# A change to a kernel

A Trainium2 kernel in raw Bass for eight cores. Each change is traced through the code before it is run; then its result is given, and at the end why.

## The inputs

From the reference program:

~~~python
kernel_name = 'mk_recurrent_d1_jaxref_r8_1c3831'
~~~

The reference program's inputs, by name, type and shape, before any split over the cores:

~~~text
L0_attn_x: float32 [32, 256, 128]
L0_attn_rel_pos: float32 [16, 256]
L0_attn_in_proj_w: float32 [384, 128]
L0_attn_in_proj_b: float32 [384]
L0_attn_out_w: float32 [128, 128]
L0_attn_out_b: float32 [128]
L0_attn_w1: float32 [512, 128]
L0_attn_b1: float32 [512]
L0_attn_w2: float32 [128, 512]
L0_attn_b2: float32 [128]
L0_attn_ln1_g: float32 [128]
L0_attn_ln1_b: float32 [128]
L0_attn_ln2_g: float32 [128]
L0_attn_ln2_b: float32 [128]
L0_ffn_W_r: float32 [128, 128]
L0_ffn_W_k: float32 [128, 128]
L0_ffn_W_v: float32 [128, 128]
L0_ffn_mu_r: float32 [128]
L0_ffn_mu_k: float32 [128]
~~~

## The kernel

This version passes the check below. Parts that the changes do not touch are left out, as marked.

~~~python
from contextlib import ExitStack
import numpy as np
import concourse.bass as bass
from concourse import mybir
CORES = 8
ALL_BATCHES, SEQ, EMB, HEADS = 32, 256, 128, 16
BATCHES = ALL_BATCHES // CORES
PAIRS = BATCHES // 2
LAST, LATE = BATCHES - 1, BATCHES - 2
HEAD_DIM = EMB // HEADS
TILE = 128
TT = SEQ // TILE
HIDDEN = 4 * EMB
FT = HIDDEN // TILE
EPS = 1e-5
BOTH_SCALE, BOTH_OFFSET = 1 + EPS, EPS * EPS
MASKED = -1e30
QSCALE = HEAD_DIM ** -0.5
PARTS = 3
STACK = PARTS * (PARTS + 1) // 2 * HEAD_DIM
HALF = HEADS // 2
GROUP = 4
GROUPS = HEADS // GROUP
ALL_GROUPS = BATCHES * GROUPS
SCORES = TILE + SEQ
UNITS = 3
SQUARE = 32
TURN_LAG = 1
VALUE_LAG = 2
CHAIN = 9
THIRD_BY_SCALAR = (0, 3, 5, 8, 9, 10, 13, 14)
WARM_PRODUCTS = 10
C_ID = 0
C_WQ = C_ID + EMB
C_WK_ATT = C_WQ + EMB
C_BQ = C_WK_ATT + EMB
C_BK = C_BQ + 1
C_G1 = C_BK + 1
C_L1 = C_G1 + 1
C_G2 = C_L1 + 1
C_L2 = C_G2 + 1
C_MR = C_L2 + 1
C_MK = C_MR + 1
C_BV = C_MK + 1
C_B1 = C_BV + 1
C_MIX = C_B1 + FT
C_WV_ATT = C_MIX
C_WR = C_WV_ATT + EMB
C_WK = C_WR + EMB
C_WV = C_WK + EMB
C_MLP = C_WV + EMB
C_WO = C_MLP
C_W1 = C_WO + EMB
C_W2 = C_W1 + HIDDEN
C_BO = C_W2 + HIDDEN
C_B2 = C_BO + EMB
C_ALL = C_B2 + EMB
F32 = mybir.dt.float32
BF16 = mybir.dt.bfloat16
ALU = mybir.AluOpType
ACT = mybir.ActivationFunctionType
LOWS = [2] + [1] * (BATCHES - 1)
XH_BANK = ["psP0", "psB2", "psP1", "psP0"]
XN0_BANK = ["psP1", "psO", "psB2", "psO"]
Q_BANK = ["psB0", "psP0", "psB0", "psP1"]
K_BANK = ["psB1", "psA1", "psB1", "psP0"]
V_BANK = ["psB2", "psO"]
MIX_K_BANK = ["psP1", "psP1"]
MIX_R_BANK = ["psP0", "psP1"]
MIX_Y_BANK = ["psP0", "psP1"]
LATE_BANK = {(LAST, "attend"): "psB0", (LAST, "middle"): "psB1", (LATE, "middle"): "psB2"}
BIAS_BANK = "psP1"
LAST_UP_BANK = ["psA0", "psA1", "psB0", "psB2"]
LAST_DOWN_BANK = ["psO", "psB1"]
def group_heads(grp):
    return [grp // 2 * HALF + 2 * j + grp % 2 for j in range(GROUP)]
def head_of(n):
    return n // HEADS, group_heads(n % HEADS // GROUP)[n % GROUP]
def first_step(b):
    return (b + 1) * GROUPS - 1 + VALUE_LAG
def gated_block(nc, x, consts, rel_qk, out):
    parts_dram = nc.dram_tensor("parts_dram", (BATCHES, 2, PARTS, HEAD_DIM, HEADS, SEQ), BF16).ap()
    with ExitStack() as ctx:
        def sb(name, shape, dt=F32):
            return ctx.enter_context(nc.sbuf_tensor(name, shape, dt))
        def sem(name):
            return ctx.enter_context(nc.semaphore(name))
        cst = sb("cst", [128, C_ALL])
        ident = cst[:, C_ID:C_ID + EMB]
        wqs = sb("wqs", [128, EMB])
        bqs = sb("bqs", [128, 1])
        neghalf = sb("neghalf", [128, 2, BATCHES, TT])
        warm = sb("warm", [128, 1])
        idle = sb("idle", [128, 512], BF16)
        relA = sb("relA", [128, HEADS, SEQ])
        xin = sb("xin", [128, BATCHES, TT, EMB])
        stats = sb("stats", [128, BATCHES, TT, 6])
        mv = sb("mv", [128, BATCHES, TT, 2])
        lna = sb("lna", [128, 2, BATCHES, TT])
        rstd = sb("rstd", [128, 2, BATCHES, TT])
        negmean = sb("negmean", [128, BATCHES, TT])
        xn0 = sb("xn0", [128, BATCHES, TT, EMB])
        xh = sb("xh", [128, 2, TT, EMB])
        xn0T = sb("xn0T", [128, BATCHES, SEQ + 1])
        xn1T = sb("xn1T", [128, BATCHES, SEQ])
        rest = sb("rest", [128, 2, 2, SEQ])
        parts = sb("parts", [128, 2, PARTS, 2, SEQ], BF16)
        vst = sb("vst", [128, BATCHES, TT, HEADS, 32])
        dx = sb("dx", [128, 2, SEQ])
        xrT = sb("xrT", [128, 2, SEQ])
        xkT = sb("xkT", [128, 2, SEQ])
        krelu = sb("krelu", [128, 2 * SEQ])
        thr = sb("thr", [128, PAIRS, 2 * SEQ])
        thy = sb("thy", [128, 2 * SEQ])
        gate = sb("gate", [128, BATCHES, SEQ])
        qst = sb("qst", [STACK, BATCHES, HEADS, SEQ], BF16)
        kst = sb("kst", [STACK, BATCHES, HEADS, SEQ], BF16)
        score = sb("score", [128, 2, GROUP, SCORES])
        negmax = sb("negmax", [128, ALL_GROUPS * GROUP, TT])
        prob = sb("prob", [128, 2, UNITS, 512])
        heads = sb("heads", [128, 2, SEQ // SQUARE, 2, 2, HEAD_DIM])
        rsum = sb("rsum", [128, 2, SEQ // SQUARE, 2])
        on = sb("on", [128, SEQ // SQUARE, 2, 2, HEAD_DIM])
        bo = sb("bo", [128, EMB])
        onT = sb("onT", [128, SEQ])
        xb = sb("xb", [128, TT, EMB])
        x1 = sb("x1", [128, 2, TT, EMB])
        x1b = sb("x1b", [128, TT, EMB])
        gated = sb("gated", [128, TT, EMB])
        base = sb("base", [128, 2, TT, EMB])
        stats2 = sb("stats2", [128, TT, 6])
        mv2 = sb("mv2", [128, TT, 2])
        lnb = sb("lnb", [128, 3, TT])
        xh2 = sb("xh2", [128, TT, EMB])
        xmT = sb("xmT", [128, SEQ])
        hT = sb("hT", [128, FT, SEQ])
        gy = sb("gy", [128, TT, EMB])
        yo = sb("yo", [128, 2, TT, EMB])
        bank = {name: ctx.enter_context(nc.psum_tensor(name, [128, 512], F32))
                for name in ("psA0", "psA1", "psB0", "psB1", "psB2", "psO", "psP0", "psP1")}
        s_x = [sem(f"s_xin{b}") for b in range(BATCHES)]
        s_cqk, s_cmix, s_cmlp = sem("s_cqk"), sem("s_cmix"), sem("s_cmlp")
        s_relA = [sem(f"s_relA{h}") for h in range(2)]
        s_wq, s_fill, s_vfill, s_idle = sem("s_wq"), sem("s_fill"), sem("s_vfill"), sem("s_idle")
        s_stats, s_mv, s_lna, s_rstd = sem("s_stats"), sem("s_mv"), sem("s_lna"), sem("s_rstd")
        s_negmean, s_xh = sem("s_negmean"), sem("s_xh")
        s_xn0 = [sem(f"s_xnorm{b}") for b in range(BATCHES)]
        s_xTps, s_xn1T, s_xn0T = sem("s_xTps"), sem("s_xn1T"), sem("s_xn0T")
        s_qps, s_kaps, s_hi_q, s_hi = sem("s_qps"), sem("s_kaps"), sem("s_hi_q"), sem("s_hi")
        s_rest, s_mid = sem("s_rest"), sem("s_mid")
        s_low = [sem(f"s_low{b}") for b in range(BATCHES)]
        s_pout = [sem(f"s_pout{c}") for c in range(PARTS)]
        s_once = [sem(f"s_once{b}") for b in range(BATCHES)]
        s_stack = [sem(f"s_stack{b}") for b in range(BATCHES)]
        s_vps, s_v = sem("s_vps"), sem("s_v")
        s_dx, s_xk, s_xr = sem("s_dx"), sem("s_xk"), sem("s_xr")
        s_kps, s_krelu, s_kact = sem("s_kps"), sem("s_krelu"), sem("s_kact")
        s_rps, s_thr, s_yps, s_y2 = sem("s_rps"), sem("s_thr"), sem("s_yps"), sem("s_y2")
        s_thy, s_gate = sem("s_thy"), sem("s_gate")
        s_sps, s_max, s_turned, s_prob = sem("s_sps"), sem("s_max"), sem("s_turned"), sem("s_prob")
        s_less01, s_less2, s_less3 = sem("s_less01"), sem("s_less2"), sem("s_less3")
        s_pv, s_heads, s_rsum, s_on = sem("s_pv"), sem("s_heads"), sem("s_rsum"), sem("s_on")
        s_onT, s_attps, s_bvps, s_bo = sem("s_onT"), sem("s_attps"), sem("s_bvps"), sem("s_bo")
        s_xb, s_x1, s_st2, s_mv2 = sem("s_xb"), sem("s_x1"), sem("s_st2"), sem("s_mv2")
        s_var2, s_ln2, s_mean2 = sem("s_var2"), sem("s_ln2"), sem("s_mean2")
        s_xh2, s_x1b = sem("s_xh2"), sem("s_x1b")
        s_x2Tps, s_xmT, s_upps = sem("s_x2Tps"), sem("s_xmT"), sem("s_upps")
        s_h, s_hv = sem("s_h"), sem("s_hv")
        s_dnps, s_gy, s_gated, s_base = sem("s_dnps"), sem("s_gy"), sem("s_gated"), sem("s_base")
        s_halves = sem("s_halves")
        s_yo = [sem(f"s_yo{b}") for b in range(BATCHES)]
        s_out = [sem(f"s_out{b}") for b in range(BATCHES)]
        def col(c):
            return cst[:, c:c + 1]
        def spread(c):
            return cst[:, c:c + EMB].unsqueeze(1).to_broadcast([128, TT, EMB])
        def chains(s):
            return [(b, s - first_step(b)) for b in range(BATCHES) if 0 <= s - first_step(b) <= CHAIN]
        def chain_bank(b, job):
            late_bank = LATE_BANK.get((b, job))
            swap = b % 2 ^ (job == "up1")
            return late_bank or f"psP{swap}"
        block = ctx.enter_context(nc.Block())
        @block.sync
        def _(sp):
            xv = x.rearrange("b (t p) e -> b p t e", p=TILE)
            ov = out.rearrange("b (t p) e -> b p t e", p=TILE)
            def load_rel(h):
                heads = slice(h * HALF, (h + 1) * HALF)
                sp.dma_start(relA[:, heads], rel_qk[:, heads]).then_inc(s_relA[h], 16)
            def store_parts(b):
                last_rows = slice(STACK - HEAD_DIM, STACK)
                for c, (made, value) in enumerate(((s_hi, b + 1), (s_mid, 2 * b + 2), (s_low[b], LOWS[b]))):
                    sp.wait_ge(made, value)
                    stored = slice(0, 1) if c == PARTS - 1 else slice(0, 2)
                    sp.dma_start(parts_dram[b, stored, c].rearrange("i d h q -> (d h) i q"),
                                 parts[:, b % 2, c, stored]).then_inc(s_pout[c], 16)
                    if c == 0:
                        sp.dma_start(qst[last_rows, b], parts[:, b % 2, c, 0]).then_inc(s_once[b], 16)
                    if c == PARTS - 1:
                        sp.dma_start(kst[last_rows, b], parts[:, b % 2, c, 1]).then_inc(s_once[b], 16)
            def load_stack(b):
                def rows(c):
                    first = c * PARTS * HEAD_DIM
                    return slice(first, first + (PARTS - c) * HEAD_DIM)
                for c in range(PARTS - 1):
                    sp.wait_ge(s_pout[c], 16 * (b + 1))
                    part = parts_dram[b, 1, c:c + 1].rearrange("c d h q -> c d (h q)")
                    sp.dma_start(kst[rows(c), b], part.to_broadcast(
                        [PARTS - c, HEAD_DIM, HEADS * SEQ])).then_inc(s_stack[b], 16)
                for c in reversed(range(PARTS - 1)):
                    sp.wait_ge(s_pout[PARTS - 1 - c], 16 * (b + 1))
                    sp.dma_start(qst[rows(c), b], parts_dram[b, 0, 0:PARTS - c].rearrange(
                        "c d h q -> (c d) (h q)")).then_inc(s_stack[b], 16)
            def store_out(b):
                sp.wait_ge(s_yo[b], 1)
                sp.dma_start(ov[b], yo[:, b % 2]).then_inc(s_out[b], 16)
            def store_half(b, t):
                sp.wait_ge(s_halves, t + 1)
                sp.dma_start(ov[b, :, t], yo[:, b % 2, t]).then_inc(s_out[b], 16)
            sp.dma_start(xin[:, 0], xv[0]).then_inc(s_x[0], 16)
            sp.dma_start(cst[:, 0:C_MIX], consts[:, 0:C_MIX]).then_inc(s_cqk, 16)
            for b in range(1, BATCHES):
                sp.dma_start(xin[:, b], xv[b]).then_inc(s_x[b], 16)
            sp.dma_start(cst[:, C_MIX:C_MLP], consts[:, C_MIX:C_MLP]).then_inc(s_cmix, 16)
            load_rel(0)
            store_parts(0)
            load_stack(0)
            store_parts(1)
            load_rel(1)
            load_stack(1)
            sp.dma_start(cst[:, C_MLP:C_ALL], consts[:, C_MLP:C_ALL]).then_inc(s_cmlp, 16)
            for b in range(2, BATCHES):
                store_parts(b)
                load_stack(b)
            for b in range(LAST):
                store_out(b)
            for t in range(TT):
                store_half(LAST, t)
            for b in range(BATCHES):
                sp.wait_ge(s_out[b], 16 * TT if b == LAST else 16)
        @block.gpsimd
        def _(pool):
            def power(b0, b1, n):
                pool.wait_ge(s_lna, n)
                nc.gpsimd.tensor_tensor(rstd[:, :, b0:b1], lna[:, :, b0:b1], neghalf[:, :, b0:b1],
                                        ALU.pow).then_inc(s_rstd, 1)
            def norm0(b):
                pool.wait_ge(s_rstd, min(b + 2, 4))
                pool.wait_ge(s_negmean, min(b + 1, 3))
                for t in range(TT):
                    ins = nc.gpsimd.tensor_scalar(xn0[:, b, t], xin[:, b, t], negmean[:, b, t:t + 1],
                                                  rstd[:, 0, b, t:t + 1], ALU.add, ALU.mult)
                ins.then_inc(s_xn0[b], 1)
            def low(b):
                pool.wait_ge(s_mid, 2 * b + 2)
                if b >= 2:
                    pool.wait_ge(s_pout[2], 16 * (b - 1))
                    pool.wait_ge(s_once[b - 2], 16 * 2)
                nc.gpsimd.tensor_tensor(parts[:, b % 2, 2], rest[:, b % 2], parts[:, b % 2, 1],
                                        ALU.subtract).then_inc(s_low[b], 1)
            def differences(p):
                pool.wait_ge(s_xn0T, 2 * p + 2)
                if p:
                    pool.wait_ge(s_xk, p)
                    pool.wait_ge(s_xr, p)
                both = slice(2 * p, 2 * p + 2)
                nc.gpsimd.tensor_tensor(dx[:], xn0T[:, both, 1:SEQ + 1], xn0T[:, both, 0:SEQ],
                                        ALU.subtract).then_inc(s_dx, 1)
            def square(p):
                pool.wait_ge(s_krelu, p + 1)
                nc.gpsimd.tensor_tensor(krelu[:], krelu[:], krelu[:], ALU.mult).then_inc(s_kact, 1)
            def less_max(g):
                pool.wait_ge(s_max, GROUP * g + 2)
                for t, keys in enumerate((slice(0, TILE), slice(TILE, SCORES))):
                    rows = score[:, g % 2, 0:2, keys]
                    top = negmax[:, GROUP * g:GROUP * g + 2, t].unsqueeze(2).to_broadcast(list(rows.shape))
                    ins = nc.gpsimd.tensor_tensor(rows, top, rows, ALU.subtract)
                ins.then_inc(s_less01, 1)
            def residual(b):
                pool.wait_ge(s_bo, 1)
                pool.wait_ge(s_xn0[b], 1)
                if b:
                    pool.wait_ge(s_x1, TT * b)
                bias = bo[:].unsqueeze(1).to_broadcast([128, TT, EMB])
                nc.gpsimd.tensor_tensor(xb[:], xn0[:, b], bias, ALU.add).then_inc(s_xb, 1)
            def power2(b):
                pool.wait_ge(s_var2, b + 1)
                nc.gpsimd.tensor_tensor(lnb[:, 1], lnb[:, 0], neghalf[:, 0, 0], ALU.pow).then_inc(s_ln2, 1)
            def norm2(b):
                nc.gpsimd.tensor_scalar(lnb[:, 2], mv2[:, :, 0], -1.0, 1.0, ALU.mult, ALU.mult).then_inc(s_mean2, 1)
                pool.wait_ge(s_ln2, b + 1)
                pool.wait_ge(s_mean2, b + 1)
                if b:
                    pool.wait_ge(s_x2Tps, b)
                for t in range(TT):
                    ins = nc.gpsimd.tensor_scalar(xh2[:, t], x1[:, b % 2, t], lnb[:, 2, t:t + 1],
                                                  lnb[:, 1, t:t + 1], ALU.add, ALU.mult)
                ins.then_inc(s_xh2, 1)
            def without_down(b):
                pool.wait_ge(s_cmlp, 16)
                nc.gpsimd.tensor_tensor(x1b[:], x1[:, b % 2], spread(C_B2), ALU.add).then_inc(s_x1b, 1)
                pool.wait_ge(s_x1b, b + 1)
                pool.wait_ge(s_gate, b // 2 + 1)
                nc.gpsimd.tensor_tensor(gated[:], x1b[:], gate[:, b].rearrange("p (t e) -> p t e", t=TT),
                                        ALU.mult).then_inc(s_gated, 1)
                pool.wait_ge(s_gated, b + 1)
                nc.gpsimd.tensor_tensor(base[:, b % 2], gated[:], xin[:, b], ALU.add).then_inc(s_base, 1)
            def finish(b):
                pool.wait_ge(s_gy, b + 1)
                pool.wait_ge(s_base, b + 1)
                if b >= 2:
                    pool.wait_ge(s_out[b - 2], 16)
                nc.gpsimd.tensor_tensor(yo[:, b % 2], gy[:], base[:, b % 2], ALU.add).then_inc(s_yo[b], 1)
            nc.gpsimd.memset(neghalf[:], -0.5).then_inc(s_fill, 1)
            nc.gpsimd.memset(xn0T[:, :, 0:1], 0.0).then_inc(s_fill, 1)
            nc.gpsimd.memset(vst[:, 1:BATCHES], 0.0).then_inc(s_fill, 1)
            pool.wait_ge(s_fill, 3)
            pool.wait_ge(s_vfill, 1)
            for i in (1, 0):
                pool.wait_ge(s_lna, 1)
                nc.gpsimd.tensor_tensor(rstd[:, i, 0], lna[:, i, 0], neghalf[:, i, 0], ALU.pow).then_inc(s_rstd, 1)
            for gg in range(2):
                column = vst[:].rearrange("p s t (m g) w -> p (s t m) g w", g=2)[:, :, gg, 16 + 8 * gg:17 + 8 * gg]
                nc.gpsimd.memset(column, 1.0).then_inc(s_fill, 1)
            power(1, 2, 2)
            norm0(1)
            power(2, BATCHES, 3)
            norm0(2)
            norm0(3)
            differences(0)
            low(1)
            low(2)
            for s in range(ALL_GROUPS):
                if s == 2:
                    square(0)
                if s == 7:
                    square(1)
                less_max(s)
                if s == 2:
                    differences(1)
                if s == 3:
                    low(3)
                for b, at in chains(s):
                    if at == 1:
                        residual(b)
                    if at == 3 and b < LATE:
                        power2(b)
                        norm2(b)
                    if at == 6:
                        without_down(b)
                    if at == 8:
                        finish(b)
            power2(LATE)
            residual(LAST)
            finish(LATE - 1)
            power2(LAST)
            without_down(LATE)
            without_down(LAST)
            finish(LATE)
        @block.scalar
        def _(act):
            def turned(b):
                act.wait_ge(s_xTps, 2 * b + 1)
                nc.scalar.activation(xn1T[:, b], bank[XH_BANK[b]][:, 0:SEQ], ACT.Identity, scale=col(C_G1),
                                     bias=col(C_L1)).then_inc(s_xn1T, 1)
            def turned0(b):
                act.wait_ge(s_xTps, 2 * b + 2)
                nc.scalar.activation(xn0T[:, b, 1:SEQ + 1], bank[XN0_BANK[b]][:, 0:SEQ],
                                     ACT.Copy).then_inc(s_xn0T, 1)
            def high(b):
                act.wait_ge(s_qps, b + 1)
                if b >= 2:
                    act.wait_ge(s_pout[0], 16 * (b - 1))
                    act.wait_ge(s_once[b - 2], 16 * 2)
                nc.scalar.activation(parts[:, b % 2, 0, 0], bank[Q_BANK[b]][:, 0:SEQ], ACT.Identity,
                                     bias=bqs[:]).then_inc(s_hi_q, 1)
                act.wait_ge(s_kaps, b + 1)
                nc.scalar.activation(parts[:, b % 2, 0, 1], bank[K_BANK[b]][:, 0:SEQ], ACT.Identity,
                                     bias=col(C_BK)).then_inc(s_hi, 1)
            def middle(b):
                if b >= 2:
                    act.wait_ge(s_pout[1], 16 * (b - 1))
                for i in range(2):
                    act.wait_ge(s_rest, 2 * b + i + 1)
                    nc.scalar.activation(parts[:, b % 2, 1, i], rest[:, b % 2, i], ACT.Copy).then_inc(s_mid, 1)
            def values(p):
                act.wait_ge(s_vps, p + 1)
                dst = vst[:, 2 * p:2 * p + 2].rearrange("p s t h w -> p (s t h w)")
                dst = bass.AP(dst.tensor, dst.offset,
                              [list(dst.ap[0]), [64, 2 * TT * HEADS // 2], [32 + HEAD_DIM, 2], [1, HEAD_DIM]])
                nc.scalar.activation(dst, bank[V_BANK[p]][:].rearrange("p (m g w) -> p m g w", g=2, w=HEAD_DIM),
                                     ACT.Copy).then_inc(s_v, 1)
            def relu_k(p):
                act.wait_ge(s_kps, p + 1)
                if p:
                    act.wait_ge(s_yps, p)
                nc.scalar.activation(krelu[:], bank[MIX_K_BANK[p]][:], ACT.Relu, scale=0.5).then_inc(s_krelu, 1)
            def tanh_r(p):
                act.wait_ge(s_rps, p + 1)
                nc.scalar.activation(thr[:, p], bank[MIX_R_BANK[p]][:], ACT.Tanh, scale=0.5).then_inc(s_thr, 1)
            def tanh_y(p):
                act.wait_ge(s_y2, p + 1)
                if p:
                    act.wait_ge(s_gate, p)
                nc.scalar.activation(thy[:], thr[:, p], ACT.Tanh).then_inc(s_thy, 1)
            def less_max(g, j, done):
                n = GROUP * g + j
                act.wait_ge(s_max, n + 1)
                for t, keys in enumerate((slice(0, TILE), slice(TILE, SCORES))):
                    rows = score[:, g % 2, j, keys]
                    ins = nc.scalar.activation(rows, rows, ACT.Identity, scale=-1.0, bias=negmax[:, n, t:t + 1])
                ins.then_inc(done, 1)
            def exponentiate(g, i):
                act.wait_ge(s_turned, GROUP * g + (2 if i == 0 else GROUP))
                if g >= 2:
                    act.wait_ge(s_pv, g - 1)
                nc.scalar.activation(prob[:, g % 2, i], bank[f"psB{i}"][:], ACT.Exp).then_inc(s_prob, 1)
            def take_middle(b):
                act.wait_ge(s_x2Tps, b + 1)
                if b:
                    act.wait_ge(s_upps, 2 * b)
                nc.scalar.activation(xmT[:], bank[chain_bank(b, "middle")][:, 0:SEQ], ACT.Identity, scale=col(C_G2),
                                     bias=col(C_L2)).then_inc(s_xmT, 1)
            def hidden(b, i):
                act.wait_ge(s_upps, 2 * b + i + 1)
                if b:
                    act.wait_ge(s_dnps, b)
                ps = bank[chain_bank(b, f"up{i}")]
                for j in range(2):
                    k = 2 * i + j
                    ins = nc.scalar.activation(hT[:, k], ps[:, j * SEQ:(j + 1) * SEQ], ACT.Relu, bias=col(C_B1 + k))
                ins.then_inc(s_h, 1)
            act.wait_ge(s_fill, 1)
            nc.scalar.activation(warm[:], neghalf[:, 0, 0, 0:1], ACT.Exp)
            act.wait_ge(s_cqk, 16)
            turned(0)
            act.wait_ge(s_wq, 1)
            high(0)
            turned(1)
            middle(0)
            turned0(0)
            turned0(1)
            high(1)
            turned(2)
            middle(1)
            turned(3)
            high(2)
            turned0(2)
            turned0(3)
            middle(2)
            for s in range(ALL_GROUPS):
                g = s - TURN_LAG
                if s == 0:
                    relu_k(0)
                for b, at in chains(s):
                    if at == 6:
                        hidden(b, 1)
                if g >= 0:
                    exponentiate(g, 0)
                    exponentiate(g, 1)
                if s == 0:
                    tanh_r(0)
                if s == 7:
                    tanh_r(1)
                for b, at in chains(s):
                    if at == 4:
                        take_middle(b)
                if g >= 0:
                    exponentiate(g, 2)
                if s == 0:
                    act.wait_ge(s_fill, 5)
                    values(0)
                    values(1)
                    high(3)
                if s == 1:
                    middle(3)
                if s == 6:
                    tanh_y(0)
                if s == 10:
# ... lines 481 to 503 left out
        def _(dve):
            def token_stats(b):
                dve.wait_ge(s_x[b], 16)
                for t in range(TT):
                    ins = nc.vector.bn_stats(stats[:, b, t], xin[:, b, t])
                ins.then_inc(s_stats, 1)
            def token_means(b):
                dve.wait_ge(s_stats, b + 1)
                for t in range(TT):
                    ins = nc.vector.bn_aggr(mv[:, b, t], stats[:, b, t])
                ins.then_inc(s_mv, 1)
            def norm_args(b0, b1):
                dve.wait_ge(s_mv, b1)
                v = mv[:, b0:b1, :, 1]
                nc.vector.tensor_scalar(lna[:, 1, b0:b1], v, BOTH_SCALE, BOTH_OFFSET, ALU.mult, ALU.add)
                nc.vector.tensor_scalar(lna[:, 0, b0:b1], v, EPS, None, ALU.add).then_inc(s_lna, 1)
                nc.vector.tensor_scalar(negmean[:, b0:b1], mv[:, b0:b1, :, 0], -1.0, None,
                                        ALU.mult).then_inc(s_negmean, 1)
            def norm1(b):
                if b >= 2:
                    dve.wait_ge(s_xTps, 2 * (b - 2) + 1)
                for t in range(TT):
                    ins = nc.vector.tensor_scalar(xh[:, b % 2, t], xin[:, b, t], mv[:, b, t, 0:1],
                                                  rstd[:, 1, b, t:t + 1], ALU.subtract, ALU.mult)
                ins.then_inc(s_xh, 1)
            def remainder(b):
                if b >= 2:
                    dve.wait_ge(s_low[b - 2], LOWS[b - 2])
                dve.wait_ge(s_wq, 1)
                dve.wait_ge(s_hi_q, b + 1)
                nc.vector.scalar_tensor_tensor(out=rest[:, b % 2, 0], in0=bank[Q_BANK[b]][:, 0:SEQ], scalar=bqs[:],
                                               in1=parts[:, b % 2, 0, 0], op0=ALU.add,
                                               op1=ALU.subtract).then_inc(s_rest, 1)
                dve.wait_ge(s_hi, b + 1)
                nc.vector.scalar_tensor_tensor(out=rest[:, b % 2, 1], in0=bank[K_BANK[b]][:, 0:SEQ], scalar=col(C_BK),
                                               in1=parts[:, b % 2, 0, 1], op0=ALU.add,
                                               op1=ALU.subtract).then_inc(s_rest, 1)
            def mix(p, dst, c, done, used):
                both = slice(2 * p, 2 * p + 2)
                dve.wait_ge(s_dx, p + 1)
                if p:
                    dve.wait_ge(used, p)
                nc.vector.scalar_tensor_tensor(out=dst[:], in0=dx[:], scalar=col(c), in1=xn0T[:, both, 0:SEQ],
                                               op0=ALU.mult, op1=ALU.add).then_inc(done, 1)
            def product(p):
                dve.wait_ge(s_yps, p + 1)
                dve.wait_ge(s_thr, p + 1)
                nc.vector.scalar_tensor_tensor(out=thr[:, p], in0=thr[:, p], scalar=1.0, in1=bank[MIX_Y_BANK[p]][:],
                                               op0=ALU.add, op1=ALU.mult).then_inc(s_y2, 1)
            def gates(p):
                dve.wait_ge(s_thy, p + 1)
                nc.vector.scalar_tensor_tensor(out=gate[:, 2 * p:2 * p + 2].rearrange("p b n -> p (b n)"), in0=thy[:],
                                               scalar=1.0, in1=thr[:, p], op0=ALU.add, op1=ALU.mult).then_inc(s_gate, 1)
            def row_max(n):
                b, h = head_of(n)
                ps = bank[f"psA{n % 2}"]
                if b == 0 and n % (HEADS // 2) == 0:
                    dve.wait_ge(s_relA[h // HALF], 16)
                if n >= 2 * GROUP:
                    dve.wait_ge(s_turned, n - 2 * GROUP + 1)
                dve.wait_ge(s_sps, n + 1)
                for t, keys in enumerate((slice(0, TILE), slice(TILE, SCORES))):
                    ins = nc.vector.tensor_tensor_reduce(
                        out=score[:, n // GROUP % 2, n % GROUP, keys], in0=ps[:, keys],
# ... lines 568 to 570 left out
            def less_max(g, j, done):
                n = GROUP * g + j
                dve.wait_ge(s_max, n + 1)
                for t, keys in enumerate((slice(0, TILE), slice(TILE, SCORES))):
                    rows = score[:, g % 2, j, keys]
                    ins = nc.vector.tensor_scalar(rows, rows, negmax[:, n, t:t + 1], -1.0, ALU.subtract, ALU.mult)
                ins.then_inc(done, 1)
            def turn_heads(b, u):
                dve.wait_ge(s_pv, b * GROUPS + 2 * (u + 1))
                nc.vector.transpose(heads[:, u].rearrange("p n i g w -> p (n i g w)"),
                                    bank["psO"][:, u * SEQ:(u + 1) * SEQ]).then_inc(s_heads, 1)
            def normalise(b, u):
                dve.wait_ge(s_heads, 2 * b + u + 1)
                nc.vector.reciprocal(rsum[:, u], heads[:, u, :, 1, :, 0]).then_inc(s_rsum, 1)
                dve.wait_ge(s_rsum, 2 * b + u + 1)
                nc.vector.tensor_tensor(
                    on[:, :, u], heads[:, u, :, 0],
                    rsum[:, u].unsqueeze(3).to_broadcast([128, SEQ // SQUARE, 2, HEAD_DIM]), ALU.mult).then_inc(s_on, 1)
            def turn_back(b):
                dve.wait_ge(s_on, 2 * b + 2)
                if b:
                    dve.wait_ge(s_attps, b)
                nc.vector.transpose(onT[:], on[:].rearrange("p n u g w -> p (n u g w)")).then_inc(s_onT, 1)
            def add_biases():
                dve.wait_ge(s_bvps, 1)
                nc.vector.tensor_tensor(bo[:], bank[BIAS_BANK][:, 0:EMB], cst[:, C_BO:C_BO + EMB],
                                        ALU.add).then_inc(s_bo, 1)
# ... lines 598 to 616 left out
            def norm2(b):
                dve.wait_ge(s_ln2, b + 1)
                dve.wait_ge(s_x2Tps, b)
                for t in range(TT):
                    ins = nc.vector.tensor_scalar(xh2[:, t], x1[:, b % 2, t], mv2[:, t, 0:1], lnb[:, 1, t:t + 1],
                                                  ALU.subtract, ALU.mult)
                ins.then_inc(s_xh2, 1)
            def relu(k, ps):
                return nc.vector.tensor_scalar(hT[:, k], ps, col(C_B1 + k), 0.0, ALU.add, ALU.max)
            def gate_down(b):
                dve.wait_ge(s_dnps, b + 1)
                dve.wait_ge(s_gate, b // 2 + 1)
                if b:
                    dve.wait_ge(s_yo[b - 1], 1)
                ps = bank[chain_bank(b, "down")]
                nc.vector.tensor_tensor(gy[:], ps[:, 0:SEQ].rearrange("p (t e) -> p t e", t=TT),
                                        gate[:, b].rearrange("p (t e) -> p t e", t=TT), ALU.mult).then_inc(s_gy, 1)
            nc.vector.memset(idle[:], 0.0).then_inc(s_idle, 1)
            nc.vector.memset(vst[:, 0], 0.0).then_inc(s_vfill, 1)
            token_stats(0)
            token_means(0)
# ... lines 638 to 659 left out
            for i in range(2):
                dve.wait_ge(s_mid, i + 1)
                nc.vector.tensor_tensor(parts[:, 0, 2, i], rest[:, 0, i], parts[:, 0, 1, i],
                                        ALU.subtract).then_inc(s_low[0], 1)
            dve.wait_ge(s_rstd, 4)
# ... lines 665 to 732 left out
            for t in range(TT):
                dve.wait_ge(s_gy, LAST + t + 1)
                nc.vector.tensor_tensor(yo[:, LAST % 2, t], gy[:, t], base[:, LAST % 2, t],
                                        ALU.add).then_inc(s_halves, 1)
        @block.tensor
        def _(pe):
            released = {}
            def claim(name, *by):
                for done, value in released.get(name, ()):
                    pe.wait_ge(done, value)
                released[name] = by
                return bank[name]
            def turn(dst, src):
                return nc.tensor.transpose(dst, src, ident)
            def weights(c, n=EMB):
                return cst[:, c:c + n]
            def keep_warm(n):
                for _ in range(n):
                    nc.tensor.matmul(bank["psA0"][:], idle[:, 0:128], idle[:], start=True, stop=True)
            def turn_tokens(b):
                ps = claim(XH_BANK[b], (s_xn1T, b + 1))
                pe.wait_ge(s_xh, b + 1)
                for t in range(TT):
                    ins = turn(ps[:, t * TILE:(t + 1) * TILE], xh[:, b % 2, t])
                ins.then_inc(s_xTps, 1)
                ps = claim(XN0_BANK[b], (s_xn0T, b + 1))
                pe.wait_ge(s_xn0[b], 1)
                for t in range(TT):
                    ins = turn(ps[:, t * TILE:(t + 1) * TILE], xn0[:, b, t])
                ins.then_inc(s_xTps, 1)
            def project_qk(b):
                q_bank, k_bank = claim(Q_BANK[b], (s_rest, 2 * b + 1)), claim(K_BANK[b], (s_rest, 2 * b + 2))
                pe.wait_ge(s_xn1T, b + 1)
                nc.tensor.matmul(q_bank[:, 0:SEQ], wqs[:], xn1T[:, b], start=True, stop=True).then_inc(s_qps, 1)
                nc.tensor.matmul(k_bank[:, 0:SEQ], weights(C_WK_ATT), xn1T[:, b], start=True,
                                 stop=True).then_inc(s_kaps, 1)
            def project_v(p):
                ps = claim(V_BANK[p], (s_v, p + 1))
                for n in range(2 * TT):
                    b, t = 2 * p + n // TT, n % TT
                    ins = nc.tensor.matmul(ps[:, n * EMB:(n + 1) * EMB], xn1T[:, b, t * TILE:(t + 1) * TILE],
                                           weights(C_WV_ATT), start=True, stop=True)
                ins.then_inc(s_vps, 1)
            def mix_k(p):
                ps = claim(MIX_K_BANK[p], (s_krelu, p + 1))
                pe.wait_ge(s_xk, p + 1)
                nc.tensor.matmul(ps[:], weights(C_WK), xkT[:], start=True, stop=True).then_inc(s_kps, 1)
            def mix_r(p):
                ps = claim(MIX_R_BANK[p], (s_thr, p + 1))
                pe.wait_ge(s_xr, p + 1)
                for n in range(2 * TT):
                    ins = nc.tensor.matmul(ps[:, n * EMB:(n + 1) * EMB],
                                           xrT[:, n // TT, n % TT * TILE:(n % TT + 1) * TILE], weights(C_WR),
                                           start=True, stop=True)
                ins.then_inc(s_rps, 1)
            def mix_y(p):
                ps = claim(MIX_Y_BANK[p], (s_y2, p + 1))
                pe.wait_ge(s_kact, p + 1)
                for n in range(2 * TT):
                    ins = nc.tensor.matmul(ps[:, n * EMB:(n + 1) * EMB], krelu[:, n * TILE:(n + 1) * TILE],
                                           weights(C_WV), start=True, stop=True)
                ins.then_inc(s_yps, 1)
            def scores(n):
                b, h = head_of(n)
                ps = claim(f"psA{n % 2}", (s_max, n + 1))
                if n % HEADS == 0:
                    pe.wait_ge(s_stack[b], 16 * 2 * (PARTS - 1))
                    pe.wait_ge(s_once[b], 16 * 2)
                nc.tensor.matmul(ps[:, 0:TILE], qst[:, b, h, 0:TILE], kst[:, b, h, 0:TILE], start=True, stop=True)
                nc.tensor.matmul(ps[:, TILE:SCORES], qst[:, b, h, TILE:SEQ], kst[:, b, h, :], start=True,
                                 stop=True).then_inc(s_sps, 1)
            def turn_scores(n):
                g, j = n // GROUP, n % GROUP
                if j == 0:
                    claim("psB0", (s_prob, UNITS * g + 1))
                    claim("psB2", (s_prob, UNITS * g + 3))
                    pe.wait_ge(s_less01, g + 1)
                if j == 2:
                    claim("psB1", (s_prob, UNITS * g + 2))
                    pe.wait_ge(s_less2, g + 1)
                if j == 3:
                    pe.wait_ge(s_less3, g + 1)
                rows = score[:, g % 2, j]
                first = bank[f"psB{j // 2}"][:, j % 2 * SEQ:(j % 2 + 1) * SEQ]
                for t in range(TT):
                    turn(first[:, t * TILE:(t + 1) * TILE], rows[:, t * TILE:(t + 1) * TILE])
                turn(bank["psB2"][:, j * TILE:(j + 1) * TILE], rows[:, SEQ:SCORES]).then_inc(s_turned, 1)
            def weigh_values(g):
                b, grp = g // GROUPS, g % GROUPS
                u, gg = grp // 2, grp % 2
                if grp == 0:
                    claim("psO", (s_heads, 2 * b + 2))
                    pe.wait_ge(s_v, b // 2 + 1)
                pe.wait_ge(s_prob, UNITS * (g + 1))
                for kt in range(TT):
                    for j in range(GROUP):
                        w = vst[:, b, kt, group_heads(grp)[j], :]
                        if kt == 0:
                            o = bank["psO"][32 * j:32 * j + 32, u * SEQ:(u + 1) * SEQ]
                            pr = prob[:, g % 2, j // 2, (j % 2) * SEQ:(j % 2 + 1) * SEQ]
                        else:
                            o = bank["psO"][32 * j:32 * j + 32, u * SEQ + TILE:(u + 1) * SEQ]
                            pr = prob[:, g % 2, 2, j * TILE:(j + 1) * TILE]
                        ins = nc.tensor.matmul(o, w, pr, start=(gg == 0 and kt == 0), stop=(gg == 1 and kt == 1),
                                               skip_group_check=True)
                ins.then_inc(s_pv, 1)
            def weigh_bias():
                ps = claim(BIAS_BANK, (s_bo, 1))
                pe.wait_ge(s_cmlp, 16)
                nc.tensor.matmul(ps[:, 0:EMB], col(C_BV).to_broadcast([128, TILE]), weights(C_WO), start=True,
                                 stop=True).then_inc(s_bvps, 1)
            def attend(b):
                ps = claim(chain_bank(b, "attend"), (s_x1, TT * (b + 1)))
                pe.wait_ge(s_onT, b + 1)
                pe.wait_ge(s_cmlp, 16)
                for t in range(TT):
                    ins = nc.tensor.matmul(ps[:, t * EMB:(t + 1) * EMB], onT[:, t * TILE:(t + 1) * TILE],
                                           weights(C_WO), start=True, stop=True)
                ins.then_inc(s_attps, 1)
            def turn_middle(b):
                ps = claim(chain_bank(b, "middle"), (s_xmT, b + 1))
                pe.wait_ge(s_xh2, b + 1)
                for t in range(TT):
                    ins = turn(ps[:, t * TILE:(t + 1) * TILE], xh2[:, t])
                ins.then_inc(s_x2Tps, 1)
            def up(b, i):
                for j in range(2):
                    up_part(b, i, j)
            def up_part(b, i, j):
                name = chain_bank(b, f"up{i}")
                if j == 0:
                    claim(name, (s_h, 2 * b + i + 1))
                    pe.wait_ge(s_xmT, b + 1)
                k = 2 * i + j
                ins = nc.tensor.matmul(bank[name][:, j * SEQ:(j + 1) * SEQ], weights(C_W1 + k * TILE), xmT[:],
                                       start=True, stop=True)
                if j == 1:
                    ins.then_inc(s_upps, 1)
            def down_half(b, t):
                name = chain_bank(b, "down")
                ps = claim(name, (s_gy, b + 1)) if t == 0 else bank[name]
                for k in range(FT):
                    if k % 2 == 0:
                        pe.wait_ge(s_h, 2 * b + k // 2 + 1)
                    ins = nc.tensor.matmul(ps[:, t * EMB:(t + 1) * EMB], hT[:, k, t * TILE:(t + 1) * TILE],
                                           weights(C_W2 + k * EMB), start=(k == 0), stop=(k == FT - 1))
                if t == TT - 1:
                    ins.then_inc(s_dnps, 1)
            def last_up(k):
                ps = claim(LAST_UP_BANK[k])
                pe.wait_ge(s_xmT, BATCHES)
                nc.tensor.matmul(ps[:, 0:SEQ], weights(C_W1 + k * TILE), xmT[:], start=True,
                                 stop=True).then_inc(s_upps, 1)
            def last_down(k):
                done = k // 2 + 1
                if k % 2 == 0:
                    pe.wait_ge(s_h, 2 * LAST + done)
                else:
                    pe.wait_ge(s_hv, done)
                for t in range(TT):
                    ins = nc.tensor.matmul(bank[LAST_DOWN_BANK[t]][:, 0:EMB], hT[:, k, t * TILE:(t + 1) * TILE],
                                           weights(C_W2 + k * EMB), start=(k == 0), stop=(k == FT - 1))
                    if k == FT - 1:
                        ins.then_inc(s_dnps, 1)
# ... lines 897 to 977 left out
def kernel(**inputs):
# ... lines 979 to 981 left out
    def t(w):
        return np.ascontiguousarray(w.T)
    def row(v):
        return np.tile(v[None, :], (128, 1))
    def column(v):
        return v[:, None]
    order = np.arange(EMB).reshape(HEADS, HEAD_DIM).T.reshape(-1)
    w_q, w_k, w_v = a["L0_attn_in_proj_w"].reshape(3, EMB, EMB)
    b_q, b_k, b_v = a["L0_attn_in_proj_b"].reshape(3, EMB)
    turned = np.arange(EMB).reshape(2, GROUP, 2, HEAD_DIM).transpose(1, 0, 2, 3).reshape(-1)
    w2 = t(a["L0_attn_w2"]).reshape(FT, TILE, EMB).transpose(1, 0, 2).reshape(TILE, HIDDEN)
    consts = np.ascontiguousarray(np.concatenate([
# ... lines 994 to 998 left out
        t(a["L0_attn_out_w"])[turned], t(a["L0_attn_w1"]), w2, row(a["L0_attn_out_b"]), row(a["L0_attn_b2"])], axis=1))
    rel = np.concatenate([np.full((HEADS, TILE), MASKED, np.float32), a["L0_attn_rel_pos"][:, :SEQ]], axis=1)
    i, j = np.arange(TILE)[:, None], np.arange(SEQ)[None, :]
    rel_qk = np.ascontiguousarray(rel[:, TILE + (SEQ - TILE) + i - j].transpose(1, 0, 2))
# ... lines 1003 to 1005 left out
    args = [nc.dram_tensor("in_x", (BATCHES, SEQ, EMB), F32, kind="ExternalInput").ap()]
    args += [nc.dram_tensor(name, v.shape, F32, kind="ExternalInput").ap() for name, v in shared.items()]
    args.append(nc.dram_tensor("out_0", (BATCHES, SEQ, EMB), F32, kind="ExternalOutput").ap())
# ... lines 1009 to 1013 left out
~~~

## The check

Each version is built for the chip and then run in the instruction-level simulator with its race detector on. The run must end, and the outputs must be finite and agree with the reference within bounds. A version can fail by a data race, a semaphore race, a deadlock, NaN or inf, wrong values, a read of memory that it has not written, or a refusal by the build. The simulator fills memory that was never written with NaN and refuses most reads of bytes that still belong to an earlier tile.

## Change 1, to the kernel above

~~~diff
--- before.py
+++ after.py
@@ -19,6 +19,7 @@
 PARTS = 3
 STACK = PARTS * (PARTS + 1) // 2 * HEAD_DIM
 HALF = HEADS // 2
+SLOTS = 2
 GROUP = 4
 GROUPS = HEADS // GROUP
 ALL_GROUPS = BATCHES * GROUPS
@@ -113,8 +114,8 @@
         thr = sb("thr", [128, PAIRS, 2 * SEQ])
         thy = sb("thy", [128, 2 * SEQ])
         gate = sb("gate", [128, BATCHES, SEQ])
-        qst = sb("qst", [STACK, BATCHES, HEADS, SEQ], BF16)
-        kst = sb("kst", [STACK, BATCHES, HEADS, SEQ], BF16)
+        qst = sb("qst", [128, SLOTS, HEADS, SEQ], BF16)
+        kst = sb("kst", [128, SLOTS, HEADS, SEQ], BF16)
         score = sb("score", [128, 2, GROUP, SCORES])
         negmax = sb("negmax", [128, ALL_GROUPS * GROUP, TT])
         prob = sb("prob", [128, 2, UNITS, 512])
@@ -152,6 +153,7 @@
         s_pout = [sem(f"s_pout{c}") for c in range(PARTS)]
         s_once = [sem(f"s_once{b}") for b in range(BATCHES)]
         s_stack = [sem(f"s_stack{b}") for b in range(BATCHES)]
+        s_zero = [sem(f"s_zero{slot}") for slot in range(SLOTS)]
         s_vps, s_v = sem("s_vps"), sem("s_v")
         s_dx, s_xk, s_xr = sem("s_dx"), sem("s_xk"), sem("s_xr")
         s_kps, s_krelu, s_kact = sem("s_kps"), sem("s_krelu"), sem("s_kact")
@@ -196,9 +198,12 @@
                     sp.dma_start(parts_dram[b, stored, c].rearrange("i d h q -> (d h) i q"),
                                  parts[:, b % 2, c, stored]).then_inc(s_pout[c], 16)
                     if c == 0:
-                        sp.dma_start(qst[last_rows, b], parts[:, b % 2, c, 0]).then_inc(s_once[b], 16)
+                        sp.wait_ge(s_zero[b % SLOTS], 2)
+                        if b >= SLOTS:
+                            sp.wait_ge(s_sps, HEADS * (b - 1))
+                        sp.dma_start(qst[last_rows, b % SLOTS], parts[:, b % 2, c, 0]).then_inc(s_once[b], 16)
                     if c == PARTS - 1:
-                        sp.dma_start(kst[last_rows, b], parts[:, b % 2, c, 1]).then_inc(s_once[b], 16)
+                        sp.dma_start(kst[last_rows, b % SLOTS], parts[:, b % 2, c, 1]).then_inc(s_once[b], 16)
             def load_stack(b):
                 def rows(c):
                     first = c * PARTS * HEAD_DIM
@@ -206,11 +211,11 @@
                 for c in range(PARTS - 1):
                     sp.wait_ge(s_pout[c], 16 * (b + 1))
                     part = parts_dram[b, 1, c:c + 1].rearrange("c d h q -> c d (h q)")
-                    sp.dma_start(kst[rows(c), b], part.to_broadcast(
+                    sp.dma_start(kst[rows(c), b % SLOTS], part.to_broadcast(
                         [PARTS - c, HEAD_DIM, HEADS * SEQ])).then_inc(s_stack[b], 16)
                 for c in reversed(range(PARTS - 1)):
                     sp.wait_ge(s_pout[PARTS - 1 - c], 16 * (b + 1))
-                    sp.dma_start(qst[rows(c), b], parts_dram[b, 0, 0:PARTS - c].rearrange(
+                    sp.dma_start(qst[rows(c), b % SLOTS], parts_dram[b, 0, 0:PARTS - c].rearrange(
                         "c d h q -> (c d) (h q)")).then_inc(s_stack[b], 16)
             def store_out(b):
                 sp.wait_ge(s_yo[b], 1)
@@ -314,16 +319,19 @@
                 nc.gpsimd.tensor_tensor(yo[:, b % 2], gy[:], base[:, b % 2], ALU.add).then_inc(s_yo[b], 1)
             nc.gpsimd.memset(neghalf[:], -0.5).then_inc(s_fill, 1)
             nc.gpsimd.memset(xn0T[:, :, 0:1], 0.0).then_inc(s_fill, 1)
-            nc.gpsimd.memset(vst[:, 1:BATCHES], 0.0).then_inc(s_fill, 1)
-            pool.wait_ge(s_fill, 3)
-            pool.wait_ge(s_vfill, 1)
+            for stack in (qst, kst):
+                nc.gpsimd.memset(stack[:, 1].rearrange("p h q -> p (h q)").bitcast(F32), 0.0).then_inc(s_zero[1], 1)
+            pool.wait_ge(s_fill, 2)
             for i in (1, 0):
                 pool.wait_ge(s_lna, 1)
                 nc.gpsimd.tensor_tensor(rstd[:, i, 0], lna[:, i, 0], neghalf[:, i, 0], ALU.pow).then_inc(s_rstd, 1)
+            nc.gpsimd.memset(vst[:, 1:BATCHES], 0.0).then_inc(s_fill, 1)
+            power(1, 2, 2)
+            pool.wait_ge(s_fill, 3)
+            pool.wait_ge(s_vfill, 1)
             for gg in range(2):
                 column = vst[:].rearrange("p s t (m g) w -> p (s t m) g w", g=2)[:, :, gg, 16 + 8 * gg:17 + 8 * gg]
                 nc.gpsimd.memset(column, 1.0).then_inc(s_fill, 1)
-            power(1, 2, 2)
             norm0(1)
             power(2, BATCHES, 3)
             norm0(2)
@@ -433,6 +441,8 @@
                 ins.then_inc(s_h, 1)
             act.wait_ge(s_fill, 1)
             nc.scalar.activation(warm[:], neghalf[:, 0, 0, 0:1], ACT.Exp)
+            for stack in (qst, kst):
+                nc.scalar.memzero(stack[:, 0].rearrange("p h q -> p (h q)").bitcast(F32)).then_inc(s_zero[0], 1)
             act.wait_ge(s_cqk, 16)
             turned(0)
             act.wait_ge(s_wq, 1)
@@ -794,12 +804,13 @@
                 ins.then_inc(s_yps, 1)
             def scores(n):
                 b, h = head_of(n)
+                slot = b % SLOTS
                 ps = claim(f"psA{n % 2}", (s_max, n + 1))
                 if n % HEADS == 0:
                     pe.wait_ge(s_stack[b], 16 * 2 * (PARTS - 1))
                     pe.wait_ge(s_once[b], 16 * 2)
-                nc.tensor.matmul(ps[:, 0:TILE], qst[:, b, h, 0:TILE], kst[:, b, h, 0:TILE], start=True, stop=True)
-                nc.tensor.matmul(ps[:, TILE:SCORES], qst[:, b, h, TILE:SEQ], kst[:, b, h, :], start=True,
+                nc.tensor.matmul(ps[:, 0:TILE], qst[:, slot, h, 0:TILE], kst[:, slot, h, 0:TILE], start=True, stop=True)
+                nc.tensor.matmul(ps[:, TILE:SCORES], qst[:, slot, h, TILE:SEQ], kst[:, slot, h, :], start=True,
                                  stop=True).then_inc(s_sps, 1)
             def turn_scores(n):
                 g, j = n // GROUP, n % GROUP
~~~

### Trace

1. The hunks, in the diff's order.
 - `SLOTS = 2`: a new constant.
 - `qst`, `kst`: shape `[48, 4, 16, 256]` becomes `[128, 2, 16, 256]` in BF16.
 - `s_zero`: two new semaphores, one per slot.
 - `store_parts`: at `c == 0`, waits on `s_zero[b % SLOTS]` and, for b >= 2, on `s_sps`; destinations are indexed by `b % SLOTS`.
 - `load_stack`: destinations are indexed by `b % SLOTS`.
 - Pool prologue: two memsets of slot 1; first wait is `s_fill` 2; the `vst` memset and `power(1, 2, 2)` move; the `s_fill` 3 and `s_vfill` waits move behind them.
 - ACT prologue: `memzero` of slot 0 of both stacks.
 - `scores`: reads slot `b % 2` over all 128 partitions.

2. Shapes and space. STACK = 3*4/2*8 = 48. One partition held 4*16*256*2 = 32768 bytes per stack and now holds 16384. The Bass notes say the allocator reserves the bytes on all partitions, so space shrinks by 32 KiB in total. Semaphores: the printed list gives about 105 with the two new ones, against the 256 on the core, of which some are reserved.

3. Are rows 48 to 127 written before `scores` reads them? The operands are `qst[:, slot, h, 0:TILE]` and `kst[:, slot, h, ...]`, so the contraction takes 128 rows. Row owners are: `rows(0)` = 0..23, `rows(1)` = 24..39, `last_rows` = 40..47. Rows 48..127 come only from the fills. Pool fills `stack[:, 1]` for `qst` and `kst`; ACT fills `stack[:, 0]` for both. Each views 16*256 = 4096 BF16 elements as 2048 F32 words, the whole slot on all partitions. With both operands zero there, the extra products are 0*0, and later batches overwrite only rows 0..47, so the zeros survive for b = 2 and 3.

4. Is the zero fill ordered before the DMA writes and the PE reads? SP executes `sp.wait_ge(s_zero[b % SLOTS], 2)` before the first `qst` DMA of each batch. Each `s_zero` semaphore receives exactly two increments of 1, from one engine, so 2 means both stacks of that slot are clear. The `kst` row-40 DMA (c == 2) and every `load_stack` DMA are issued later on the same SP stream, hence after that wait. PE waits `s_stack[b]` 64 and `s_once[b]` 32 at n % 16 == 0. Those are raised by DMAs issued after the wait, so fill, `s_zero`, SP, DMA and PE form a chain. It closes for b = 0 and b = 1, and b = 2, 3 meet an `s_zero` already at 2.

5. Can batch 2's DMAs overwrite slot 0 while batch 0's heads are still read? For b = 2 the line is `sp.wait_ge(s_sps, HEADS * (b - 1))` = 16. `s_sps` is raised once per head, on the second matmul; 16 means n = 0..15, all of batch 0. The TensorE page says matmuls start and end in program order, so the first matmul of each head is done as well. For b = 3 the value is 32, covering batch 1, which used slot 1. A one-batch slip would have shown as 0 for b = 2; it does not. The first destination written after it is `qst` rows 40..47; `kst` and the loads follow on SP.

6. Count of full DMA increments. `s_once[b]` still takes two DMAs (32) and `s_stack[b]` four (64 = 16*2*(3-1)). These are waited for in full, so the DMA page's warning about partial counts does not bite.

7. Does the new SP wait block something that heads 0..15 need? SP before `store_parts(2)` has issued both `load_rel`, both first stacks, and the constants up to `s_cmlp`. What SP withholds is the rest of `store_parts(2)`, `load_stack(2)`, batch 3, and the `store_out` calls.
 - ACT `high(2)`, `high(3)`: need `s_pout[0]` 16 and 32, `s_once[0]`, `s_once[1]`; all from batches 0 and 1.
 - ACT `middle(3)`: `s_pout[1]` 32, batch 1.
 - Pool `low(2)`, `low(3)`: `s_pout[2]` 16 and 32, batches 0 and 1.
 - PE `scores(0..31)`: stacks 0 and 1 only.
 So `s_sps` reaches 16 and then 32 without batch 2's stack. `scores(32)` waits on stack 2, whose release needed only 16; `scores(48)` waits on stack 3, which needed 32. `s_low[3]` comes from Pool at s == 3. Pool `finish(2)` needs `s_out[0]`, which SP issues after batch 3's loads; no score waits on that. The PE main loop is among lines left out, but the heads' order is bound by `s_sps` counts, so an out-of-order head would already have upset `row_max`, which waits `n + 1`.

8. Pool prologue. `s_fill` still gets five increments, all from Pool: neghalf 1, xn0T 2, vst 3, columns 4 and 5. `pool.wait_ge(s_fill, 2)` precedes the two power instructions, which read `neghalf`; `power(1, 2, 2)` later reads it too. Does column writing still follow both zero fills of `vst`? `pool.wait_ge(s_fill, 3)` and `pool.wait_ge(s_vfill, 1)` stand directly before the loop. The GPSIMD page's warning about cores running ahead is met by those waits. ACT's `s_fill` 5 still precedes `values`, so the ones columns are complete.

9. Does `power(1, 2, 2)` before the columns make a cycle? It waits `s_lna` 2 from DVE. DVE raises `s_vfill` with its second printed instruction. Part of the DVE prologue (638 to 659) is left out; the printed waits on `s_fill` are ACT's 1 and 5 and Pool's own, and nothing printed makes `s_lna` rely on the columns. The `s_rstd` sequence (1, 2, then 3, then 4) keeps its order, so DVE's `s_rstd` 4 and `norm0` counts still mean the same.

10. Operand legality. Memsets are F32 on SBUF from partition 0, four-byte aligned. DMA destinations start at partitions 0, 24 and 40 as before, and their shape `[rows, 16, 256]` is unchanged. The matmuls take K = 128, M = 128, N = 128 or 256, within one bank (384 F32 columns). Does `nc.scalar.memzero` exist and write without reading the uninitialised stack? The Trainium skill does not say. That is the one open point, a property of the builder and not of the change's logic.

11. ACT neighbours. The two fills follow the warm `Exp`, have no waits, and precede `wait_ge(s_cqk, 16)`; they delay `turned(0)` but touch nothing it reads.

12. Weighing: no printed line leaves an ordering or a count open. The riskiest new access is the DMA into slot 0 for batch 2, closed by `sp.wait_ge(s_sps, HEADS * (b - 1))`. The residue is the `memzero` method and the unseen DVE prologue. The forecast is that the version passes.

Verdict before the run: it passes the check (chance of passing: 87 in 100).

### Result

The version passed the check. It also gave the right result on a Trainium2 chip.

## Why change 1 passed

A near version failed with a data race:

~~~text
RaceCondition: Single-core race (core 0)
READ(neghalf) without proper synchronization with prior op WRITE(neghalf) which is Pool instruction #5, but this READ is only synchronized with Pool instructions through #4.
Prior Instruction I-147 :  PL Memset out=[dt.float32@neghalf_set:[[16, 128], [1, 16]]] mode=Const constant=3204448256  update:S[s_fill]++1
Current Instruction I-152 :  PL TensorTensor wait:S[s_lna]>=1 out=[dt.float32@rstd_set+8:[[16, 128], [1, 2]]] in=[dt.float32@lna_set+8:[[16, 128], [1, 2]], dt.float32@neghalf_set+8:[[16, 128], [1, 2]]] op=AluOpType.pow  update:S[s_rstd]++1
~~~

From that version to this one:

~~~diff
--- before.py
+++ after.py
@@ -322,4 +322,5 @@
             for stack in (qst, kst):
                 nc.gpsimd.memset(stack[:, 1].rearrange("p h q -> p (h q)").bitcast(F32), 0.0).then_inc(s_zero[1], 1)
+            pool.wait_ge(s_fill, 2)
             for i in (1, 0):
                 pool.wait_ge(s_lna, 1)
~~~

The stacks hold because three things are printed. Rows 48 to 127 of both slots are zero-filled. `sp.wait_ge(s_zero[b % SLOTS], 2)` puts both fills of a slot before any DMA into it. `sp.wait_ge(s_sps, HEADS * (b - 1))` holds batch 2 until 16 heads, and batch 3 until 32, are done.

The easiest place to break was the Pool prologue. The old `pool.wait_ge(s_fill, 3)` stood before the two `ALU.pow` instructions and also covered the memset of `neghalf`. The change moves the `vst` memset behind these two instructions, and that wait behind `power(1, 2, 2)` as well. The pow instructions would then wait only on `s_lna`, which DVE's `norm_args` raises and which says nothing about Pool's own memset.

The near version is exactly that: it lacks `pool.wait_ge(s_fill, 2)`. Its message names I-147, the memset of `neghalf`, and I-152, the TensorTensor pow with `wait:S[s_lna]>=1`. The rule comes from the message: program order on Pool does not count as synchronisation with an earlier Pool write. In the passing version a count of 2 means both `s_fill` memsets issued so far, `neghalf` and `xn0T`, are complete.

On the chip the near version was not run. Both operands start at partition 0, so each Q7 core reads what it wrote itself; the GPSIMD page warns of a different core's write, so harm there is unlikely.

The trace in hindsight. The forecast was right. Step 8 decided it: it saw that `pool.wait_ge(s_fill, 2)` stands before the pow instructions that read `neghalf`, and that `power(1, 2, 2)` is covered too. The near run confirms that this wait matters. Step 12 ranked the slot 0 DMA as riskiest instead; steps 4 and 5 close that access correctly.

Step 7 leaned on the left-out PE loop for the order of heads, and step 9 on the left-out DVE prologue. The pass settles both for the simulator, and also step 10's doubt: `memzero` builds and leaves no NaN. The right result on the chip agrees.

To carry over. When a change moves a memset and the wait behind it past other Pool instructions, list every buffer that wait also covered, and check that each later Pool read or write of it still comes behind a wait that covers the writer, or an explicit drain, because the checker does not accept Pool program order.
